# Start-of-kernel ring credits on the scalar and vector engines of the fused LayerNorm, attention and FFN kernel

A Trainium2 kernel in raw Bass, reviewed for correctness before it was run.

## The reference

~~~python
import numpy as np
import jax
import jax.numpy as jnp
def _softmax(x, axis=-1):
    return jax.nn.softmax(x, axis=axis)
def _gelu(x):
    return jax.nn.gelu(x, approximate=True)
def _silu(x):
    return jax.nn.silu(x)
def _sigmoid(x):
    return jax.nn.sigmoid(x)
def _layernorm(x, axis=-1, eps=1e-05):
    m = jnp.mean(x, axis=axis, keepdims=True)
    v = jnp.var(x, axis=axis, keepdims=True)
    return (x - m) / jnp.sqrt(v + eps)
def _scatter_add(tgt, idx, src, axis=0):
    return tgt.at[idx].add(src)
def _segment_sum(src, seg, n):
    return jax.ops.segment_sum(src, seg, n)
kernel_name = 'mk_recurrent_d1_jaxref_r8_1c3a9b'
def setup_inputs(seed: int=0):
    np.random.seed(seed)
    _w = jnp.asarray
    def _L0_attn_setup():
        import jax, jax.numpy as jnp
        import numpy as np
        B, S, EMB = (2, 256, 512)
        NHEADS, KVHEADS, HEAD_D = (32, 8, 128)
        SPLITS = (NHEADS * HEAD_D, KVHEADS * HEAD_D, KVHEADS * HEAD_D)
        key = jax.random.key(seed)
        k1, k2, k3 = jax.random.split(key, 3)
        q = jax.random.normal(k1, (B, S, EMB), dtype=jnp.float32)
        w_qkv = jax.random.normal(k2, (sum(SPLITS), EMB), dtype=jnp.float32) * 0.02
        w_dense = jax.random.normal(k3, (EMB, NHEADS * HEAD_D), dtype=jnp.float32) * 0.02
        return {'q': q, 'w_qkv': w_qkv, 'w_dense': w_dense}
    _L0_attn_in = _L0_attn_setup()
    def _L0_ffn_setup():
        import jax, jax.numpy as jnp
        import numpy as np
        import math
        D = 512
        TOKENS = (4, 256)
        P = 0.8
        def conn_dense(kernel, x):
            w = jnp.where(kernel, jnp.asarray(1.0, x.dtype), jnp.asarray(-1.0, x.dtype))
            return x @ w
        def ei_dense(x, kernel, scale, p):
            in_dim = x.shape[-1]
            ne = round(in_dim * p)
            x_exc = x[..., :ne]
            x_inh = x[..., ne:]
            xx = jnp.concatenate([x_exc, -p / (1.0 - p) * x_inh], axis=-1)
            return scale * conn_dense(kernel, xx)
        key = jax.random.key(seed)
        ks = jax.random.split(key, 4)
        x = jax.random.normal(ks[0], (*TOKENS, D), dtype=jnp.float32)
        k0 = jax.random.bernoulli(ks[1], 0.5, (D, D))
        k1 = jax.random.bernoulli(ks[2], 0.5, (D, D))
        k2 = jax.random.bernoulli(ks[3], 0.5, (D, D))
        s = jnp.asarray(1.0 / math.sqrt(D), dtype=jnp.float32)
        return {'x': x, 'k0': k0, 's0': s, 'k1': k1, 's1': s, 'k2': k2, 's2': s}
    _L0_ffn_in = _L0_ffn_setup()
    _d = {'L0_attn_q': _L0_attn_in['q'], 'L0_attn_w_qkv': _L0_attn_in['w_qkv'], 'L0_attn_w_dense': _L0_attn_in['w_dense'], 'L0_ffn_k0': _L0_ffn_in['k0'], 'L0_ffn_s0': _L0_ffn_in['s0'], 'L0_ffn_k1': _L0_ffn_in['k1'], 'L0_ffn_s1': _L0_ffn_in['s1'], 'L0_ffn_k2': _L0_ffn_in['k2'], 'L0_ffn_s2': _L0_ffn_in['s2']}
    _x0 = _d['L0_attn_q']
    _d['L0_attn_q'] = jax.random.normal(jax.random.fold_in(jax.random.key(seed), 1), (1, 1024, 512), dtype=_x0.dtype)
    del _x0
    return _d
def reference(L0_attn_q, L0_attn_w_qkv, L0_attn_w_dense, L0_ffn_k0, L0_ffn_s0, L0_ffn_k1, L0_ffn_s1, L0_ffn_k2, L0_ffn_s2):
    def _L0_attn_ref(q, w_qkv, w_dense):
        import jax, jax.numpy as jnp
        import numpy as np
        B, S, EMB = (2, 256, 512)
        NHEADS, KVHEADS, HEAD_D = (32, 8, 128)
        SPLITS = (NHEADS * HEAD_D, KVHEADS * HEAD_D, KVHEADS * HEAD_D)
        Bq, Sq, _ = q.shape
        qkv = q @ w_qkv.T
        qs, ks, vs = jnp.split(qkv, np.cumsum(SPLITS)[:-1], axis=-1)
        G = NHEADS // KVHEADS
        qh = qs.reshape(Bq, Sq, KVHEADS, G, HEAD_D)
        kh = ks.reshape(Bq, Sq, KVHEADS, HEAD_D)
        vh = vs.reshape(Bq, Sq, KVHEADS, HEAD_D)
        scale = 1.0 / jnp.sqrt(jnp.float32(HEAD_D))
        scores = jnp.einsum('bskgd,btkd->bkgst', qh, kh) * scale
        causal = jnp.tril(jnp.ones((Sq, Sq), dtype=bool))
        scores = jnp.where(causal, scores, jnp.finfo(scores.dtype).min)
        probs = jax.nn.softmax(scores, axis=-1)
        attn = jnp.einsum('bkgst,btkd->bskgd', probs, vh)
        attn = attn.reshape(Bq, Sq, NHEADS * HEAD_D)
        return attn @ w_dense.T
    def _L0_ffn_ref(x, k0, s0, k1, s1, k2, s2):
        import jax, jax.numpy as jnp
        import numpy as np
        import math
        D = 512
        TOKENS = (4, 256)
        P = 0.8
        def conn_dense(kernel, x):
            w = jnp.where(kernel, jnp.asarray(1.0, x.dtype), jnp.asarray(-1.0, x.dtype))
            return x @ w
        def ei_dense(x, kernel, scale, p):
            in_dim = x.shape[-1]
            ne = round(in_dim * p)
            x_exc = x[..., :ne]
            x_inh = x[..., ne:]
            xx = jnp.concatenate([x_exc, -p / (1.0 - p) * x_inh], axis=-1)
            return scale * conn_dense(kernel, xx)
        h = s0 * conn_dense(k0, x)
        h = jax.nn.relu(h) * 2.0
        h = ei_dense(h, k1, s1, P)
        h = jax.nn.relu(h) * 2.0
        return ei_dense(h, k2, s2, P)
    x = L0_attn_q
    xn = _layernorm(x, axis=-1)
    s = _L0_attn_ref(xn, L0_attn_w_qkv, L0_attn_w_dense)
    g = _silu(_L0_ffn_ref(xn, L0_ffn_k0, L0_ffn_s0, L0_ffn_k1, L0_ffn_s1, L0_ffn_k2, L0_ffn_s2))
    x = x + s * g
    return x
_drawn_inputs = setup_inputs
def setup_inputs(seed=0):
    import zlib
    import numpy as np
    out = dict(_drawn_inputs(seed))
    spreads = {}
    factors = {}
    for name, (base, spread) in spreads.items():
        noise = np.random.default_rng([zlib.crc32(name.encode()), seed]).standard_normal(out[name].shape)
        drawn = base * np.exp(spread * noise) if base else spread * noise
        out[name] = jnp.asarray(drawn.astype(out[name].dtype))
    for name, factor in factors.items():
        out[name] = (out[name] * factor).astype(out[name].dtype)
    return out
~~~

## The kernel before

This version failed with a data race:

~~~text
RaceCondition: Single-core race (core 0)
READ(std) without proper synchronization with prior op WRITE(std) which is Activation instruction #1, but this READ is only synchronized with Activation instructions through #0.
Prior Instruction I-475 : ACT Activation wait:S[ln_step]>=17 out=[dt.float32@std_set:[[8, 128], [1, 8]]] in=[dt.float32@var_eps_set:[[8, 128], [1, 8]], 0, 1, 0] func=ActivationFunctionType.Sqrt  update:S[ln_sqrt]++1
Current Instruction I-476 : ACT Activation out=[dt.float32@row_sum_set:[[8, 128], [1, 1]]] in=[dt.float32@std_set:[[8, 128], [1, 1]], 0, 1, 0] func=ActivationFunctionType.Copy  update:S[exp_done]+=2
~~~

~~~python
from contextlib import ExitStack
import concourse.bass as bass
from concourse import mybir
F32 = mybir.dt.float32
F32R = mybir.dt.float32r
BF16 = mybir.dt.bfloat16
U8 = mybir.dt.uint8
ACT = mybir.ActivationFunctionType
ALU = mybir.AluOpType
AX_X = mybir.AxisListType.X
P = 128
S, E = 1024, 512
GROUPS, HEADS = 8, 4
BLOCKS = S // P
CHUNKS = E // P
HALF = S // 2
EPS = 1e-5
SCALE = float(P) ** -0.5
MASKED = -1e37
EXC = round(E * 0.8)
INH_FACTOR = -0.8 / (1.0 - 0.8)
RAW = 5
SCORE_RING = 2
TURN_RING = 2
PT_RING = 4
ATTN_RING = 2
STAT_RING = 8
LAG = 2
PIECES = ["q0", "q1", "q2", "q3", "v", "k"]
PRO_PIECES = len(PIECES)
BODY_PIECES = HEADS + PRO_PIECES
def tri(i):
    return i * (i + 1) // 2
TURNS = tri(BLOCKS)
SCORES = HEADS * BLOCKS
def merge(first, second):
    total = [max(1, sum(c for c, _ in part)) for part in (first, second)]
    done, at, out = [0.0, 0.0], [0, 0], []
    parts = (first, second)
    while at[0] < len(first) or at[1] < len(second):
        n = 0 if at[1] == len(second) or (at[0] < len(first) and done[0] <= done[1]) else 1
        cost, item = parts[n][at[n]]
        out.append(item)
        done[n] += cost / total[n]
        at[n] += 1
    return out
def step_items(s, last):
    scores = [(3 * max(s + 2, 2) / 4, ("scores", s + 1, h)) for h in range(HEADS)]
    dense = [(12, ("dense", s - 1))]
    unit = lambda piece, half: (12, ("unit", piece, half))
    split = lambda *pieces: [(0, ("split", p)) for p in pieces]
    nxt = not last
    rest = {
        0: scores + [unit("q0", 1), unit("q1", 1)] + split("wd0", "wd1", "wd2", "wd3"),
        1: scores + dense + [unit("k", 1), unit("q2", 1)] + (split("q0", "q1") if nxt else []),
        2: scores + dense + [unit("q3", 1), unit("v", 1)] + (split("q2") if nxt else []),
        3: scores + [(4, ("vblocks", 1))] + (split("q3", "v", "k") if nxt else []) + dense
        + ([unit("q0", 0)] if nxt else []),
        4: scores + dense + ([unit("q1", 0)] if nxt else []),
        5: scores + dense + ([unit("q2", 0)] if nxt else []),
        6: scores + dense + ([unit("q3", 0), unit("v", 0)] if nxt else []),
        7: ([unit("k", 0)] if nxt else []) + dense
        + ([(1.5, ("scores", 0, h)) for h in range(HEADS)] if nxt else []),
    }[s]
    walk = []
    for j in range(s + 1 + LAG):
        if j <= s:
            walk.append((4, ("turn", s, j)))
        if j >= LAG:
            walk.append((3, ("weigh", s, j - LAG)))
    items = merge(walk, rest)
    if s == BLOCKS - 1:
        items += ([("vblocks", 0)] if nxt else []) + [("dense", s)]
    return items
def with_inverses(items):
    out, due = [], []
    for n, item in enumerate(items):
        out.append(item)
        out += [("inverse", *s[1:]) for at, s in due if at == n]
        if item[0] == "scores":
            due.append((n + 2, item))
    return out + [("inverse", *s[1:]) for at, s in due if at >= len(items)]
PROLOGUE = ([("split", p) for p in PIECES] + [("unit", p, 0) for p in PIECES]
            + [("scores", 0, h) for h in range(HEADS)] + [("vblocks", 0)])
PROLOGUE = with_inverses(PROLOGUE)
BODY = with_inverses([item for s in range(BLOCKS) for item in step_items(s, False)])
LAST = with_inverses([item for s in range(BLOCKS) for item in step_items(s, True)])
def shared(items):
    return [i for i in items if i[0] in ("unit", "vblocks", "dense")]
def has_hi(item):
    return item[0] == "vblocks" or (item[0] == "unit" and item[1] != "v")
PRO_SHARED, BODY_SHARED = len(shared(PROLOGUE)), len(shared(BODY))
PRO_HI = sum(map(has_hi, shared(PROLOGUE)))
BODY_HI = sum(map(has_hi, shared(BODY)))
class Runs:
    def __init__(self, items, g):
        self.items, self.g = items, g
        pro = items is PROLOGUE
        self.shared0 = 0 if pro else PRO_SHARED + BODY_SHARED * g
        self.hi0 = 0 if pro else PRO_HI + BODY_HI * g
        self.piece0 = 0 if pro else PRO_PIECES + BODY_PIECES * g
        self.order = shared(items)
        self.his = [i for i in self.order if has_hi(i)]
        self.splits = [i[1] for i in items if i[0] == "split"]
    def shared_no(self, item):
        return self.shared0 + self.order.index(item) + 1
    def hi_no(self, item):
        return self.hi0 + self.his.index(item) + 1
    def piece_no(self, piece):
        return self.piece0 + self.splits.index(piece) + 1
    def group_of_scores(self, block):
        return self.g + 1 if block == 0 else self.g
def raw_slot(pro, n):
    return (n if pro else PRO_PIECES + n) % RAW
def raw_turn(pro, n, g):
    return n // RAW + 1 if pro else (PRO_PIECES + n) // RAW + 1 + BODY_PIECES // RAW * g
def build(nc, x_d, wqkv_d, wd_d, k_ds, s_ds, out_d):
    assert BODY_PIECES % RAW == 0 and SCORES % SCORE_RING == 0
    assert TURNS % TURN_RING == 0 and TURNS % PT_RING == 0
    ctx = ExitStack()
    with ctx:
        def sb(name, shape, dt=F32):
            return ctx.enter_context(nc.sbuf_tensor(name, shape, dt))
        def ps(name, shape):
            return ctx.enter_context(nc.psum_tensor(name, shape, F32))
        def sem(name):
            return ctx.enter_context(nc.semaphore(name))
        xn_hi = sb("xn_hi", [P, CHUNKS, S], F32R)
        xn_lo = sb("xn_lo", [P, CHUNKS, S], F32R)
        y = sb("y", [P, BLOCKS, E])
        raw = sb("raw", [P, RAW, E])
        w_hi = sb("w_hi", [P, PRO_PIECES, CHUNKS, P], F32R)
        w_lo = sb("w_lo", [P, PRO_PIECES, CHUNKS, P], F32R)
        wd_hi = sb("wd_hi", [P, HEADS, E], F32R)
        wd_lo = sb("wd_lo", [P, HEADS, E], F32R)
        q_hi = sb("q_hi", [P, HEADS, S], F32R)
        q_lo = sb("q_lo", [P, HEADS, S], F32R)
        k_hi = sb("k_hi", [P, S], F32R)
        k_lo = sb("k_lo", [P, S], F32R)
        vt = sb("vt", [P, S])
        v_hi = sb("v_hi", [P, BLOCKS, P], F32R)
        v_lo = sb("v_lo", [P, BLOCKS, P], F32R)
        prob_even = sb("prob_even", [P, HEADS, S - P])
        prob_odd = sb("prob_odd", [P, HEADS, S])
        pt_hi = sb("pt_hi", [P, PT_RING, HEADS, P], F32R)
        pt_lo = sb("pt_lo", [P, PT_RING, HEADS, P], F32R)
        at_hi = sb("at_hi", [P, ATTN_RING, HEADS, P], F32R)
        at_lo = sb("at_lo", [P, ATTN_RING, HEADS, P], F32R)
        ident = sb("ident", [P, P])
        ident_b = sb("ident_b", [P, P], BF16)
        mask_b = sb("mask_b", [P, P], BF16)
        neg_max = sb("neg_max", [P, STAT_RING])
        row_sum = sb("row_sum", [P, STAT_RING])
        row_inv = sb("row_inv", [P, STAT_RING])
        bn = sb("bn", [P, BLOCKS, 6])
        mv = sb("mv", [P, BLOCKS, 2])
        var_eps = sb("var_eps", [P, BLOCKS])
        std = sb("std", [P, BLOCKS])
        rstd = sb("rstd", [P, BLOCKS])
        newton = sb("newton", [P, BLOCKS])
        scales = sb("scales", [P, 3])
        scales_x2 = sb("scales_x2", [P, 3])
        neg_s2 = sb("neg_s2", [P, 1])
        inh_mul = sb("inh_mul", [P, 1])
        inh_add = sb("inh_add", [P, 1])
        probs = (prob_even, prob_odd)
        x_sb = prob_odd[:, :, :].rearrange("p h (a e) -> p (h a) e", e=E)
        spare = prob_even[:, :, :].rearrange("p h s -> p (h s)").rearrange("p (n e) -> p n e", e=E)
        H_RING, E_RING = 4, 2
        h_full = spare[:, 0:H_RING, :]
        e_buf = spare[:, H_RING:H_RING + E_RING, :]
        ffn_w = (w_hi[:, 0:CHUNKS, :, :].rearrange("p n c d -> p n (c d)"),
                 w_lo[:, 0:CHUNKS, :, :].rearrange("p n c d -> p n (c d)"), wd_hi)
        ffn_in = ((xn_hi, xn_lo), (q_hi, q_lo), (xn_hi, xn_lo))
        ps_s = ps("ps_s", [P, SCORE_RING, S])
        ps_t = [ps(f"ps_t{n}", [P, HEADS, P]) for n in range(TURN_RING)]
        ps_o = ps("ps_o", [P, HEADS * P])
        ps_m = ps("ps_m", [P, E])
        banks4 = ps_s[:, :, :].rearrange("p r (a e) -> p (r a) e", e=E)
        BANKS4 = 4
        x_loaded = [sem(f"x_loaded{b}") for b in range(BLOCKS)]
        scales_loaded = sem("scales_loaded")
        raw_loaded = [sem(f"raw_loaded{n}") for n in range(RAW)]
        x_again = sem("x_again")
        stored = sem("stored")
        consts = sem("consts")
        ln_step = sem("ln_step")
        ln_sqrt = sem("ln_sqrt")
        ln_turned = sem("ln_turned")
        ln_hi = sem("ln_hi")
        ln_lo = sem("ln_lo")
        xn_ready = sem("xn_ready")
        w_hi_done = sem("w_hi_done")
        w_split = sem("w_split")
        shared_done = sem("shared_done")
        shared_hi = sem("shared_hi")
        shared_read = sem("shared_read")
        scores_done = sem("scores_done")
        max_done = sem("max_done")
        exp_done = sem("exp_done")
        inverse_done = sem("inverse_done")
        normed = sem("normed")
        turned = sem("turned")
        turn_hi = sem("turn_hi")
        turn_split = sem("turn_split")
        weighed = sem("weighed")
        attn_hi = sem("attn_hi")
        attn_split = sem("attn_split")
        ffn_w_built = sem("ffn_w_built")
        ffn_done = sem("ffn_done")
        ffn_act = sem("ffn_act")
        ffn_full = sem("ffn_full")
        ffn_lo = sem("ffn_lo")
        scaled = sem("scaled")
        fin_step = sem("fin_step")
        row_ready = sem("row_ready")
        LN_STEPS = 2 * BLOCKS + 1
        ATTN_SHARED = PRO_SHARED + BODY_SHARED * (GROUPS - 1) + len(shared(LAST))
        K_PIECE = PRO_PIECES + BODY_PIECES * (GROUPS - 1) + HEADS
        FFN_UNITS = CHUNKS * 2
        def ffn_units():
            return [(layer, half, o) for layer in range(2) for half in range(2)
                    for o in range(CHUNKS)]
        block = ctx.enter_context(nc.Block())
        @block.sync
        def _(sp):
            for b in range(BLOCKS):
                sp.dma_start(x_sb[:, b, :], x_d[b * P:(b + 1) * P, :]).then_inc(x_loaded[b], 16)
            def load(items, g):
                pro = items is PROLOGUE
                run = Runs(items, g)
                for n, piece in enumerate(run.splits):
                    if not pro or n >= RAW:
                        sp.wait_ge(w_split, run.piece0 + n + 1 - RAW)
                    slot = raw_slot(pro, n)
                    if piece.startswith("wd"):
                        src = wd_d[bass.ds(g, 1), int(piece[2]), :, :]
                    else:
                        src = wqkv_d[bass.ds(g + 1, 1), PIECES.index(piece), :, :]
                    sp.dma_start(raw[:, slot, :], src.rearrange("a p e -> (a p) e"))\
                      .then_inc(raw_loaded[slot], 16)
            load(PROLOGUE, -1)
            for n, s_d in enumerate(s_ds):
                sp.dma_start(scales[:, n:n + 1], s_d.partition_broadcast(P)).then_inc(scales_loaded, 16)
            with sp.Fori(0, GROUPS - 1) as g:
                load(BODY, g)
            load(LAST, GROUPS - 1)
            for n, k_d in enumerate(k_ds):
                sp.wait_ge(w_split, K_PIECE + n + 1 - RAW)
                slot = (K_PIECE + n) % RAW
                sp.dma_start(raw[:, slot, :].bitcast(U8).rearrange("p (c o) -> p c o", o=E),
                             k_d.rearrange("(c p) o -> p c o", p=P)).then_inc(raw_loaded[slot], 16)
            sp.wait_ge(turned, TURNS * GROUPS)
            sp.dma_start(x_sb, x_d.rearrange("(b p) e -> p b e", p=P)).then_inc(x_again, 16)
            for b in range(BLOCKS):
                sp.wait_ge(row_ready, b + 1)
                sp.dma_start(out_d[b * P:(b + 1) * P, :], y[:, b, :]).then_inc(stored, 16)
            sp.wait_ge(stored, 16 * BLOCKS)
        @block.gpsimd
        def _(pool):
            pool.memset(ident[:, :], 0.0).then_inc(consts, 1)
            pool.memset(ident_b[:, :], 0.0).then_inc(consts, 1)
            pool.memset(mask_b[:, :], 0.0).then_inc(consts, 1)
            pool.memset(inh_mul[:, :], 2.0).then_inc(consts, 1)
            pool.memset(inh_add[:, :], -1.0).then_inc(consts, 1)
            pool.wait_ge(consts, 5)
            for m in (ident, ident_b):
                pool.affine_select(out=m[:, :], in_=m[:, :], compare_op=ALU.not_equal, fill=1.0,
                                   base=0, pattern=[[-1, P]], channel_multiplier=1).then_inc(consts, 1)
            pool.affine_select(out=mask_b[:, :], in_=mask_b[:, :], compare_op=ALU.is_ge, fill=MASKED,
                               base=0, pattern=[[-1, P]], channel_multiplier=1).then_inc(consts, 1)
            first = EXC - (CHUNKS - 1) * P
            for m, v in ((inh_mul, 2.0 * INH_FACTOR), (inh_add, -INH_FACTOR)):
                pool.affine_select(out=m[:, :], in_=m[:, :], compare_op=ALU.is_ge, fill=v,
                                   base=first - 1, pattern=[[0, 1]], channel_multiplier=-1)\
                    .then_inc(consts, 1)
            pool.memset(y[:, :, :], 0.0).then_inc(consts, 1)
            def run(items, g):
                r = Runs(items, g)
                for item in items:
                    if item[0] == "scores":
                        _, i, h = item
                        n = SCORES * r.group_of_scores(i) + HEADS * i + h
                        slot = (HEADS * i + h) % STAT_RING
                        rows = probs[i % 2][:, h, 0:(i + 1) * P]
                        pool.wait_ge(inverse_done, n + 1)
                        pool.tensor_tensor(rows, rows, row_inv[:, slot:slot + 1]
                                           .to_broadcast([P, (i + 1) * P]), ALU.mult)\
                            .then_inc(normed, 1)
            run(PROLOGUE, -1)
            with pool.Fori(0, GROUPS - 1) as g:
                run(BODY, g)
            run(LAST, GROUPS - 1)
            for u, (layer, half, o) in enumerate(ffn_units()):
                hi, lo = ffn_in[layer + 1]
                pool.wait_ge(ffn_full, u + 1)
                pool.tensor_tensor(lo[:, o, half * HALF:(half + 1) * HALF], h_full[:, u % H_RING, :],
                                   hi[:, o, half * HALF:(half + 1) * HALF], ALU.subtract)\
                    .then_inc(ffn_lo, 1)
            pool.wait_ge(x_again, 16)
            for b in range(BLOCKS):
                pool.wait_ge(fin_step, 4 * b + 4)
                pool.tensor_tensor(y[:, b, :], y[:, b, :], x_sb[:, b, :], ALU.add).then_inc(row_ready, 1)
        @block.scalar
        def _(act):
            act.wait_ge(ln_step, LN_STEPS)
            act.activation(std[:, :], var_eps[:, :], ACT.Sqrt).then_inc(ln_sqrt, 1)
            act.activation(row_sum[:, 0:1], std[:, 0:1], ACT.Copy).then_inc(exp_done, SCORE_RING)
            def turn_xn(b):
                act.wait_ge(ln_turned, b + 1)
                act.activation(xn_hi[:, :, b * P:(b + 1) * P],
                               banks4[:, b % BANKS4, :].rearrange("p (c t) -> p c t", t=P),
                               ACT.Copy).then_inc(ln_hi, 1)
            def run(items, g):
                r = Runs(items, g)
                pro = items is PROLOGUE
                for item in items:
                    kind = item[0]
                    if kind == "scores":
                        _, i, h = item
                        n = SCORES * r.group_of_scores(i) + HEADS * i + h
                        slot = (HEADS * i + h) % STAT_RING
                        act.wait_ge(max_done, n + 1)
                        act.activation(probs[i % 2][:, h, 0:(i + 1) * P],
                                       ps_s[:, h % SCORE_RING, 0:(i + 1) * P],
                                       ACT.Exp, bias=neg_max[:, slot:slot + 1],
                                       accum_out=row_sum[:, slot:slot + 1]).then_inc(exp_done, 1)
                    elif kind == "turn":
                        _, i, j = item
                        t = tri(i) + j
                        act.wait_ge(turned, TURNS * g + t + 1)
                        act.activation(pt_hi[:, t % PT_RING, :, :], ps_t[t % TURN_RING][:, :, :],
                                       ACT.Copy).then_inc(turn_hi, 1)
                    elif kind == "weigh" and item[1] == item[2]:
                        i = item[1]
                        act.wait_ge(weighed, BLOCKS * g + i + 1)
                        act.activation(at_hi[:, i % ATTN_RING, :, :],
                                       ps_o[:, :].rearrange("p (h t) -> p h t", t=P),
                                       ACT.Copy).then_inc(attn_hi, 1)
                    elif kind == "unit" and item[1] != "v":
                        _, piece, half = item
                        act.wait_ge(shared_done, r.shared_no(item))
                        cols = slice(half * HALF, (half + 1) * HALF)
                        if piece == "k":
                            act.activation(k_hi[:, cols], ps_m[:, :], ACT.Copy).then_inc(shared_hi, 1)
                        else:
                            act.activation(q_hi[:, int(piece[1]), cols], ps_m[:, :], ACT.Copy,
                                           scale=SCALE).then_inc(shared_hi, 1)
                    elif kind == "vblocks":
                        half = item[1]
                        act.wait_ge(shared_done, r.shared_no(item))
                        act.activation(v_hi[:, half * 4:half * 4 + 4, :],
                                       ps_m[:, :].rearrange("p (b d) -> p b d", d=P),
                                       ACT.Copy).then_inc(shared_hi, 1)
                    elif kind == "split":
                        piece = item[1]
                        n = r.splits.index(piece)
                        slot = raw_slot(pro, n)
                        act.wait_ge(raw_loaded[slot], 16 * raw_turn(pro, n, g))
                        if piece.startswith("wd"):
                            act.wait_ge(shared_done, r.shared0)
                            dst = wd_hi[:, int(piece[2]), :]
                        else:
                            if not pro:
                                act.wait_ge(shared_done, r.shared_no(("unit", piece, 1)))
                            dst = w_hi[:, PIECES.index(piece), :, :].rearrange("p c d -> p (c d)")
                        act.activation(dst, raw[:, slot, :], ACT.Copy).then_inc(w_hi_done, 1)
            for b in range(BLOCKS):
                turn_xn(b)
            run(PROLOGUE, -1)
            with act.Fori(0, GROUPS - 1) as g:
                run(BODY, g)
            run(LAST, GROUPS - 1)
            act.wait_ge(scaled, 2)
            for u, (layer, half, o) in enumerate(ffn_units()):
                hi, _ = ffn_in[layer + 1]
                act.wait_ge(ffn_done, u + 1)
                act.activation(hi[:, o, half * HALF:(half + 1) * HALF], banks4[:, u % BANKS4, :],
                               ACT.Relu, scale=scales_x2[:, layer:layer + 1]).then_inc(ffn_act, 1)
            for b in range(BLOCKS):
                u = 2 * FFN_UNITS + b
                act.wait_ge(ffn_done, u + 1)
                if b >= E_RING:
                    act.wait_ge(fin_step, 4 * (b - E_RING) + 4)
                act.activation(e_buf[:, b % E_RING, :], banks4[:, u % BANKS4, :], ACT.Exp,
                               scale=neg_s2[:, 0:1]).then_inc(ffn_act, 1)
        @block.vector
        def _(dve):
            for b in range(BLOCKS):
                dve.wait_ge(x_loaded[b], 16)
                dve.bn_stats(bn[:, b, :], x_sb[:, b, :]).then_inc(ln_step, 1)
            for b in range(BLOCKS):
                dve.wait_ge(ln_step, b + 1)
                dve.bn_aggr(mv[:, b, :], bn[:, b, :]).then_inc(ln_step, 1)
            dve.wait_ge(ln_step, 2 * BLOCKS)
            dve.tensor_scalar(var_eps[:, :], mv[:, :, 1], EPS, None, ALU.add).then_inc(ln_step, 1)
            dve.wait_ge(ln_sqrt, 1)
            dve.reciprocal(rstd[:, :], std[:, :]).then_inc(ln_step, 1)
            dve.wait_ge(ln_step, LN_STEPS + 1)
            dve.tensor_tensor(newton[:, :], rstd[:, :], rstd[:, :], ALU.mult).then_inc(ln_step, 1)
            dve.wait_ge(ln_step, LN_STEPS + 2)
            dve.tensor_tensor(newton[:, :], newton[:, :], var_eps[:, :], ALU.mult).then_inc(ln_step, 1)
            dve.wait_ge(ln_step, LN_STEPS + 3)
            dve.tensor_scalar(newton[:, :], newton[:, :], -0.5, 1.5, ALU.mult, ALU.add)\
                .then_inc(ln_step, 1)
            dve.wait_ge(ln_step, LN_STEPS + 4)
            dve.tensor_tensor(rstd[:, :], rstd[:, :], newton[:, :], ALU.mult).then_inc(ln_step, 1)
            dve.wait_ge(ln_step, LN_STEPS + 5)
            for b in range(BLOCKS):
                dve.tensor_scalar(x_sb[:, b, :], x_sb[:, b, :], mv[:, b, 0:1], rstd[:, b:b + 1],
                                  ALU.subtract, ALU.mult).then_inc(xn_ready, 1)
            for b in range(BLOCKS):
                dve.wait_ge(ln_hi, b + 1)
                dve.tensor_tensor(xn_lo[:, :, b * P:(b + 1) * P],
                                  banks4[:, b % BANKS4, :].rearrange("p (c t) -> p c t", t=P),
                                  xn_hi[:, :, b * P:(b + 1) * P], ALU.subtract).then_inc(ln_lo, 1)
            dve.wait_ge(scales_loaded, 16 * 3)
            dve.tensor_scalar(scales_x2[:, :], scales[:, :], 2.0, None, ALU.mult).then_inc(scaled, 1)
            dve.tensor_scalar(neg_s2[:, :], scales[:, 2:3], -1.0, None, ALU.mult).then_inc(scaled, 1)
            dve.memset(newton[:, 0:1], 0.0).then_inc(turn_split, TURN_RING)
            dve.memset(var_eps[:, 0:1], 0.0).then_inc(attn_split, 1)
            dve.wait_ge(consts, 11)
            def run(items, g):
                r = Runs(items, g)
                pro = items is PROLOGUE
                for item in items:
                    kind = item[0]
                    if kind == "scores":
                        _, i, h = item
                        n = SCORES * r.group_of_scores(i) + HEADS * i + h
                        slot = (HEADS * i + h) % STAT_RING
                        dve.wait_ge(scores_done, n + 1)
                        dve.tensor_reduce(neg_max[:, slot:slot + 1],
                                          ps_s[:, h % SCORE_RING, 0:(i + 1) * P], AX_X, ALU.max,
                                          negate=True).then_inc(max_done, 1)
                    elif kind == "inverse":
                        _, i, h = item
                        n = SCORES * r.group_of_scores(i) + HEADS * i + h
                        slot = (HEADS * i + h) % STAT_RING
                        dve.wait_ge(exp_done, n + 1 + SCORE_RING)
                        dve.reciprocal(row_inv[:, slot:slot + 1], row_sum[:, slot:slot + 1])\
                            .then_inc(inverse_done, 1)
                    elif kind == "turn":
                        _, i, j = item
                        t = tri(i) + j
                        dve.wait_ge(turn_hi, TURNS * g + t + 1)
                        dve.tensor_tensor(pt_lo[:, t % PT_RING, :, :], ps_t[t % TURN_RING][:, :, :],
                                          pt_hi[:, t % PT_RING, :, :], ALU.subtract)\
                            .then_inc(turn_split, 1)
                    elif kind == "weigh" and item[1] == item[2]:
                        i = item[1]
                        dve.wait_ge(attn_hi, BLOCKS * g + i + 1)
                        dve.tensor_tensor(at_lo[:, i % ATTN_RING, :, :],
                                          ps_o[:, :].rearrange("p (h t) -> p h t", t=P),
                                          at_hi[:, i % ATTN_RING, :, :], ALU.subtract)\
                            .then_inc(attn_split, 1)
                    elif kind == "unit":
                        _, piece, half = item
                        cols = slice(half * HALF, (half + 1) * HALF)
                        if piece == "v":
                            dve.wait_ge(shared_done, r.shared_no(item))
                            dve.tensor_copy(vt[:, cols], ps_m[:, :]).then_inc(shared_read, 1)
                            continue
                        dve.wait_ge(shared_hi, r.hi_no(item))
                        if piece == "k":
                            dve.tensor_tensor(k_lo[:, cols], ps_m[:, :], k_hi[:, cols],
                                              ALU.subtract).then_inc(shared_read, 1)
                        else:
                            h = int(piece[1])
                            dve.scalar_tensor_tensor(out=q_lo[:, h, cols], in0=ps_m[:, :],
                                                     scalar=SCALE, in1=q_hi[:, h, cols],
                                                     op0=ALU.mult, op1=ALU.subtract)\
                                .then_inc(shared_read, 1)
                    elif kind == "vblocks":
                        half = item[1]
                        dve.wait_ge(shared_hi, r.hi_no(item))
                        dve.tensor_tensor(v_lo[:, half * 4:half * 4 + 4, :],
                                          ps_m[:, :].rearrange("p (b d) -> p b d", d=P),
                                          v_hi[:, half * 4:half * 4 + 4, :], ALU.subtract)\
                            .then_inc(shared_read, 1)
                    elif kind == "dense":
                        i = item[1]
                        dve.wait_ge(shared_done, r.shared_no(item))
                        dve.wait_ge(shared_read, r.shared_no(item) - 1)
                        dve.tensor_tensor(y[:, i, :], ps_m[:, :], y[:, i, :], ALU.add)\
                            .then_inc(shared_read, 1)
                    elif kind == "split":
                        piece = item[1]
                        slot = raw_slot(pro, r.splits.index(piece))
                        dve.wait_ge(w_hi_done, r.piece_no(piece))
                        if piece.startswith("wd"):
                            hi, lo = (w[:, int(piece[2]), :] for w in (wd_hi, wd_lo))
                        else:
                            hi, lo = (w[:, PIECES.index(piece), :, :].rearrange("p c d -> p (c d)")
                                      for w in (w_hi, w_lo))
                        dve.tensor_tensor(lo, raw[:, slot, :], hi, ALU.subtract).then_inc(w_split, 1)
            run(PROLOGUE, -1)
            with dve.Fori(0, GROUPS - 1) as g:
                run(BODY, g)
            run(LAST, GROUPS - 1)
            for layer in range(3):
                slot = (K_PIECE + layer) % RAW
                bits = raw[:, slot, :].bitcast(U8).rearrange("p (c o) -> p c o", o=E)
                dve.wait_ge(raw_loaded[slot], 16 * ((K_PIECE + layer) // RAW + 1))
                dve.wait_ge(shared_done, ATTN_SHARED)
                whole = CHUNKS if layer == 0 else CHUNKS - 1
                dve.tensor_scalar(ffn_w[layer][:, 0:whole, :], bits[:, 0:whole, :], 2.0, -1.0,
                                  ALU.mult, ALU.add).then_inc(ffn_w_built, 1)
                if layer:
                    dve.tensor_scalar(ffn_w[layer][:, whole, :], bits[:, whole, :], inh_mul[:, 0:1],
                                      inh_add[:, 0:1], ALU.mult, ALU.add).then_inc(ffn_w_built, 1)
            for u, (layer, half, o) in enumerate(ffn_units()):
                dve.wait_ge(ffn_act, u + 1)
                if u >= H_RING:
                    dve.wait_ge(ffn_lo, u + 1 - H_RING)
                else:
                    dve.wait_ge(normed, SCORES * GROUPS)
                    dve.wait_ge(turned, TURNS * GROUPS)
                dve.tensor_scalar(h_full[:, u % H_RING, :], banks4[:, u % BANKS4, :],
                                  scales_x2[:, layer:layer + 1], 0.0, ALU.mult, ALU.max)\
                    .then_inc(ffn_full, 1)
            for b in range(BLOCKS):
                u = 2 * FFN_UNITS + b
                eb = e_buf[:, b % E_RING, :]
                dve.wait_ge(ffn_act, u + 1)
                dve.scalar_tensor_tensor(out=y[:, b, :], in0=banks4[:, u % BANKS4, :],
                                         scalar=scales[:, 2:3], in1=y[:, b, :],
                                         op0=ALU.mult, op1=ALU.mult).then_inc(fin_step, 1)
                dve.tensor_scalar(eb, eb, 1.0, None, ALU.add).then_inc(fin_step, 1)
                dve.wait_ge(fin_step, 4 * b + 2)
                dve.reciprocal(eb, eb).then_inc(fin_step, 1)
                dve.wait_ge(fin_step, 4 * b + 3)
                dve.tensor_tensor(y[:, b, :], y[:, b, :], eb, ALU.mult).then_inc(fin_step, 1)
        @block.tensor
        def _(pe):
            def three(out, sta, mov, start, stop):
                (sta_hi, sta_lo), (mov_hi, mov_lo) = sta, mov
                pe.matmul(out, sta_hi, mov_hi, start=start, stop=False)
                pe.matmul(out, sta_hi, mov_lo, start=False, stop=False)
                return pe.matmul(out, sta_lo, mov_hi, start=False, stop=stop)
            pe.wait_ge(consts, 10)
            for b in range(BLOCKS):
                pe.wait_ge(xn_ready, b + 1)
                if b >= BANKS4:
                    pe.wait_ge(ln_lo, b + 1 - BANKS4)
                for c in range(CHUNKS):
                    mm = pe.transpose(banks4[:, b % BANKS4, c * P:(c + 1) * P],
                                      x_sb[:, b, c * P:(c + 1) * P], ident[:, :])
                mm.then_inc(ln_turned, 1)
            pe.wait_ge(ln_lo, BLOCKS)
            def run(items, g):
                r = Runs(items, g)
                pro = items is PROLOGUE
                for item in items:
                    kind = item[0]
                    if kind == "scores":
                        _, i, h = item
                        n = SCORES * r.group_of_scores(i) + HEADS * i + h
                        if i in (0, 4):
                            half = i // 4
                            pe.wait_ge(shared_read, r.shared0 + 1 + max(
                                r.order.index(("unit", p, half)) for p in (f"q{h}", "k")))
                        pe.wait_ge(exp_done, n + 1)
                        rows = slice(i * P, (i + 1) * P)
                        sta = q_hi[:, h, rows], q_lo[:, h, rows]
                        width = (i + 1) * P
                        buf = ps_s[:, h % SCORE_RING, :]
                        for at in range(0, width, E):
                            cols = slice(at, min(at + E, width))
                            diag = at + E >= width
                            three(buf[:, cols], sta, (k_hi[:, cols], k_lo[:, cols]), True, not diag)
                        pe.matmul(buf[:, rows], ident_b[:, :], mask_b[:, :], start=False, stop=True)\
                            .then_inc(scores_done, 1)
                    elif kind == "turn":
                        _, i, j = item
                        t = tri(i) + j
                        pe.wait_ge(turn_split, TURNS * g + t + 1)
                        if j == 0:
                            pe.wait_ge(normed, SCORES * g + HEADS * (i + 1))
                        for h in range(HEADS):
                            mm = pe.transpose(ps_t[t % TURN_RING][:, h, :],
                                              probs[i % 2][:, h, j * P:(j + 1) * P], ident[:, :])
                        mm.then_inc(turned, 1)
                    elif kind == "weigh":
                        _, i, j = item
                        t = tri(i) + j
                        if (i, j) in ((0, 0), (4, 4)):
                            before = r.shared0 if j == 0 else r.shared_no(("vblocks", 1))
                            pe.wait_ge(shared_read, before)
                        if j == 0:
                            pe.wait_ge(attn_split, BLOCKS * g + i + 1)
                        pe.wait_ge(turn_split, TURNS * g + t + 1 + TURN_RING)
                        mm = three(ps_o[:, :], (v_hi[:, j, :], v_lo[:, j, :]),
                                   tuple(pt[:, t % PT_RING, :, :].rearrange("p h t -> p (h t)")
                                         for pt in (pt_hi, pt_lo)), j == 0, j == i)
                        if j == i:
                            mm.then_inc(weighed, 1)
                    elif kind == "unit":
                        _, piece, half = item
                        no = r.shared_no(item)
                        if not pro or item != r.order[0]:
                            pe.wait_ge(shared_read, no - 1)
                        if half == 0:
                            pe.wait_ge(w_split, r.piece_no(piece))
                        cols = slice(half * HALF, (half + 1) * HALF)
                        w = PIECES.index(piece)
                        for c in range(CHUNKS):
                            mm = three(ps_m[:, :], (w_hi[:, w, c, :], w_lo[:, w, c, :]),
                                       (xn_hi[:, c, cols], xn_lo[:, c, cols]), c == 0, c == CHUNKS - 1)
                        mm.then_inc(shared_done, 1)
                    elif kind == "vblocks":
                        half = item[1]
                        pe.wait_ge(shared_read, r.shared_no(item) - 1)
                        for n in range(4):
                            b = half * 4 + n
                            mm = pe.transpose(ps_m[:, n * P:(n + 1) * P], vt[:, b * P:(b + 1) * P],
                                              ident[:, :])
                        mm.then_inc(shared_done, 1)
                    elif kind == "dense":
                        i = item[1]
                        pe.wait_ge(shared_read, r.shared_no(item) - 1)
                        pe.wait_ge(attn_split, BLOCKS * g + i + 2)
                        if i == 0:
                            pe.wait_ge(w_split, r.piece_no(f"wd{HEADS - 1}"))
                        for h in range(HEADS):
                            mm = three(ps_m[:, :], (at_hi[:, i % ATTN_RING, h, :],
                                                    at_lo[:, i % ATTN_RING, h, :]),
                                       (wd_hi[:, h, :], wd_lo[:, h, :]), h == 0, h == HEADS - 1)
                        mm.then_inc(shared_done, 1)
            run(PROLOGUE, -1)
            with pe.Fori(0, GROUPS - 1) as g:
                run(BODY, g)
            run(LAST, GROUPS - 1)
            pe.wait_ge(exp_done, SCORES * GROUPS + SCORE_RING)
            for u, (layer, half, o) in enumerate(ffn_units()):
                pe.wait_ge(ffn_w_built, 1 if layer == 0 else 3)
                if u >= BANKS4:
                    pe.wait_ge(ffn_full, u + 1 - BANKS4)
                if layer:
                    pe.wait_ge(ffn_lo, CHUNKS * (half + 1))
                cols = slice(half * HALF, (half + 1) * HALF)
                for c in range(CHUNKS):
                    for part in (0, 1):
                        mm = pe.matmul(banks4[:, u % BANKS4, :],
                                       ffn_w[layer][:, c, o * P:(o + 1) * P],
                                       ffn_in[layer][part][:, c, cols],
                                       start=(c == 0 and part == 0), stop=(c == CHUNKS - 1 and part == 1))
                mm.then_inc(ffn_done, 1)
            pe.wait_ge(ffn_w_built, 5)
            for b in range(BLOCKS):
                u = 2 * FFN_UNITS + b
                if b < BANKS4:
                    pe.wait_ge(ffn_full, u + 1 - BANKS4)
                else:
                    pe.wait_ge(fin_step, 4 * (b - BANKS4) + 1)
                pe.wait_ge(ffn_lo, FFN_UNITS + CHUNKS * (b // 4 + 1))
                for c in range(CHUNKS):
                    for part in (0, 1):
                        mm = pe.matmul(banks4[:, u % BANKS4, :],
                                       ffn_in[2][part][:, c, b * P:(b + 1) * P],
                                       ffn_w[2][:, c, :],
                                       start=(c == 0 and part == 0), stop=(c == CHUNKS - 1 and part == 1))
                mm.then_inc(ffn_done, 1)
def kernel(**inputs):
    import numpy as np
    import concourse.bacc as bacc
    from concourse.bass_utils import run_bass_kernel_spmd
    x = np.ascontiguousarray(inputs["L0_attn_q"]).reshape(S, E)
    w = np.asarray(inputs["L0_attn_w_qkv"])
    wq = w[:GROUPS * HEADS * P].reshape(GROUPS, HEADS, P, CHUNKS, P)
    wk = w[GROUPS * HEADS * P:][:GROUPS * P].reshape(GROUPS, 1, P, CHUNKS, P)
    wv = w[(GROUPS * HEADS + GROUPS) * P:].reshape(GROUPS, 1, P, CHUNKS, P)
    wqkv = np.ascontiguousarray(np.concatenate([wq, wv, wk], 1).transpose(0, 1, 4, 3, 2))
    wqkv = wqkv.reshape(GROUPS, PRO_PIECES, P, E)
    wd = np.ascontiguousarray(np.asarray(inputs["L0_attn_w_dense"]).T).reshape(GROUPS, HEADS, P, E)
    arrays = {"x": x, "wqkv": wqkv, "wd": wd}
    for n in range(3):
        arrays[f"k{n}"] = np.ascontiguousarray(inputs[f"L0_ffn_k{n}"])
        arrays[f"s{n}"] = np.asarray(inputs[f"L0_ffn_s{n}"]).reshape(1)
    nc = bacc.Bacc("TRN2", target_bir_lowering=False, num_devices=1)
    ap = {name: nc.dram_tensor(name, a.shape, mybir.dt.from_np(a.dtype), kind="ExternalInput").ap()
          for name, a in arrays.items()}
    out = nc.dram_tensor("out", (S, E), F32, kind="ExternalOutput").ap()
    build(nc, ap["x"], ap["wqkv"], ap["wd"], [ap[f"k{n}"] for n in range(3)],
          [ap[f"s{n}"] for n in range(3)], out)
    result = run_bass_kernel_spmd(nc, [arrays], core_ids=[0]).results[0]["out"]
    return result.reshape(1, S, E)
~~~

## The change

The kernel opens its PSUM rings by raising `exp_done`, `turn_split` and `attn_split` in advance from small dummy instructions. The change gives those instructions a scratch tensor of their own, `credit`, one column each, so that they no longer write into `row_sum`, `newton` or `var_eps`. The ScalarE copy that reads `std` now first waits for the square root's own semaphore. The attention and FFN schedule is left as it was.

~~~diff
--- before.py
+++ after.py
@@ -160,8 +160,9 @@
         newton = sb("newton", [P, BLOCKS])
         scales = sb("scales", [P, 3])
         scales_x2 = sb("scales_x2", [P, 3])
         neg_s2 = sb("neg_s2", [P, 1])
+        credit = sb("credit", [P, 3])
         inh_mul = sb("inh_mul", [P, 1])
         inh_add = sb("inh_add", [P, 1])
         probs = (prob_even, prob_odd)
         x_sb = prob_odd[:, :, :].rearrange("p h (a e) -> p (h a) e", e=E)
@@ -304,9 +305,10 @@
         @block.scalar
         def _(act):
             act.wait_ge(ln_step, LN_STEPS)
             act.activation(std[:, :], var_eps[:, :], ACT.Sqrt).then_inc(ln_sqrt, 1)
-            act.activation(row_sum[:, 0:1], std[:, 0:1], ACT.Copy).then_inc(exp_done, SCORE_RING)
+            act.wait_ge(ln_sqrt, 1)
+            act.activation(credit[:, 0:1], std[:, 0:1], ACT.Copy).then_inc(exp_done, SCORE_RING)
             def turn_xn(b):
                 act.wait_ge(ln_turned, b + 1)
                 act.activation(xn_hi[:, :, b * P:(b + 1) * P],
                                banks4[:, b % BANKS4, :].rearrange("p (c t) -> p c t", t=P),
@@ -416,10 +418,10 @@
                                   xn_hi[:, :, b * P:(b + 1) * P], ALU.subtract).then_inc(ln_lo, 1)
             dve.wait_ge(scales_loaded, 16 * 3)
             dve.tensor_scalar(scales_x2[:, :], scales[:, :], 2.0, None, ALU.mult).then_inc(scaled, 1)
             dve.tensor_scalar(neg_s2[:, :], scales[:, 2:3], -1.0, None, ALU.mult).then_inc(scaled, 1)
-            dve.memset(newton[:, 0:1], 0.0).then_inc(turn_split, TURN_RING)
-            dve.memset(var_eps[:, 0:1], 0.0).then_inc(attn_split, 1)
+            dve.memset(credit[:, 1:2], 0.0).then_inc(turn_split, TURN_RING)
+            dve.memset(credit[:, 2:3], 0.0).then_inc(attn_split, 1)
             dve.wait_ge(consts, 11)
             def run(items, g):
                 r = Runs(items, g)
                 pro = items is PROLOGUE
~~~

## The check

The check is the build for the chip, then a run in the instruction-level simulator with its race detector on. The run must end, and the outputs must be finite and agree with the reference within bounds. The ways it can end:

A. it passes
B. a data race: two accesses to the same memory (SBUF, PSUM or DRAM) that nothing orders, a PSUM bank conflict among them
C. a semaphore race: a wait that different increments can meet, or an increment or clear that is not ordered with a wait and can change what the wait sees
D. deadlock or hang: instructions wait on each other for ever, whether the build finds the cycle, the simulator stops, or the run times out
E. NaN or inf turns up in an output or on the way
F. wrong values: finite, but they differ from the reference by more than the check allows
G. a read of memory that was never written or still holds another tile's data, or an access out of bounds
H. the build refuses the kernel: no space, an operand or instruction that the hardware rules do not allow, or a check of the builder such as low-precision accumulation
I. the chip stops the program with an error

## The review, before the run

**The reported race.** The Sqrt raises `ln_sqrt`. The copy now follows `act.wait_ge(ln_sqrt, 1)`, so the read of `std` is ordered after its write. `credit` column 0 is written by ScalarE, columns 1 and 2 by VectorE, and nothing reads them. The only other wait on `ln_sqrt` is VectorE's, also for 1. No other ScalarE instruction reads ScalarE output.

**Space.** SBUF comes to about 205.6 KiB per partition against roughly 208 usable, and `credit` adds 12 bytes. PSUM is 4 + 2 + 1 + 1 = 8 banks.

**Score ring.** PE waits `exp_done >= n+1`. With the credit of 2, exps 0..n-2 are done, so slot `h % 2` is free. VectorE then reduces, and ScalarE reads after `max_done`, so no two engines share a bank. The same wait covers `neg_max` reuse at n+8. `row_sum` reuse is covered because inverse n precedes reduce n+8 on VectorE. `row_inv` reuse is covered because PE passed `normed` for block i before scores of block i+2.

**Turn ring.** `turn_split >= 36g+t+1` with credit 2 means split t-2 is done. `pt_hi[t % 4]` is rewritten after turn t, and PE issues weigh t-3 before turn t. 36 is divisible by 2 and by 4, so slots line up across trips.

**Attention output.** `attn_split` with credit 1 frees `ps_o`. `at_hi[i % 2]` is safe because dense(i-2) precedes weigh(i,i) on PE, including dense(7) before the next group's block 1.

**`ps_m`.** Every shared item but the first waits `shared_read >= no-1`, and VectorE reads after ScalarE through `shared_hi`. The counts are 7 + 22·7 + 15 = 176 = `ATTN_SHARED`. The `y` accumulation on VectorE has its own `shared_read` wait.

**Weights.** Load m uses slot m % 5 and waits for piece m-5. The mask loads are pieces 80 to 82, waiting for `w_split` at 76 to 78. Their `raw_loaded` target is 17·16, and each slot has had 17 loads. `w_hi` is rewritten only after `unit(piece, 1)`. `wd_hi` is rewritten after `shared0`, which includes dense(7).

**Deadlock.** The engines walk one item order, and the risk is an inverse placed after the `turn` that needs it. At least two items must follow scores(s,3) before turn(s,0). In LAST step 4, scores(5,3) is followed by weigh(4,1), dense(3), turn(4,4) and more. In BODY step 7 it is followed by `vblocks` 0 and dense(7), and the inverse then closes the trip. In the prologue it is appended at the end. No cycle was found.

**Aliases.** `x_sb` is `prob_odd`; its reload waits for `turned >= 288`, the last read. `h_full` waits for both `normed` and `turned`. `e_buf` is written after FFN matmuls that PE issues behind all turns. The spare slots need 3072 of 3584 elements.

**FFN.** Bank reuse is held by `ffn_full` and `fin_step`, and the layer inputs by `ffn_lo` at 4, 8, 12 and 16. VectorE's read of `scales_x2` is ordered through ScalarE's `scaled` wait. Its first read of `y` is ordered through `ffn_w_built`, PE and `ffn_act`. The inhibitory boundary is 410 - 384 = 26 partitions, with mul -8 and add 4, which matches the reference.

**Numerics.** The mask is -1e37, finite, and exp gives 0. The FFN logits have a standard deviation near 8, so exp(-z) stays finite. The hi/lo splits drop only the lo·lo term, and the Newton step repairs the reciprocal square root. The mask matmul accumulates into columns whose written-bits the score matmuls set in the same bank, as the Trainium skill's PSUM page requires.

**Least trust.** The part beyond LayerNorm is least trusted, since the earlier run stopped before reaching it. The ordering through PE program order (`pt_hi`, `row_inv`, `probs`) is all transitive, and a miss there would show as a race. Each chain closed when traced.

A 72%, B 10%, C 3%, D 4%, E 1%, F 6%, G 1%, H 2%, I 1%.

Forecast: A.

## The result

The version deadlocked.

~~~text
DeadlockException: Deadlock detected!
simulate(): machine quiescent with 49 timeline(s) still parked — deadlock:
  core 0 I-1240: parked on SemWait { wait: SyncWait { sync_type: semaphore, id: 108, ant_name: Some("scales_loaded"), wait_mode: sem_ge_imm, wait_value: Some(48), wait_reg: None }, receive_overhead_ns: 7 }
  core 0 I-1241: parked on DeviceAcquire { device: Engine { engine: DVE, component: WAIT_STAGE }, role: OTHER, parts: DeviceParts { mask: 65535, mode: 0 } }
  core 0 I-1242: parked on DeviceAcquire { device: Engine { engine: DVE, component: WAIT_STAGE }, role: OTHER, parts: DeviceParts { mask: 65535, mode: 0 } }
  core 0 I-1243: parked on DeviceAcquire { device: Engine { engine: DVE, component: WAIT_STAGE }, role: OTHER, parts: DeviceParts { mask: 65535, mode: 0 } }
  core 0 I-1245: parked on DeviceAcquire { device: Engine { engine: DVE, component: WAIT_STAGE }, role: OTHER, parts: DeviceParts { mask: 65535, mode: 0 } }
  core 0 I-219: parked on SemWait { wait: SyncWait { sync_type: semaphore, id: 131, ant_name: Some("inverse_done"), wait_mode: sem_ge_imm, wait_value: Some(1), wait_reg: None }, receive_overhead_ns: 35 }
  core 0 I-221: parked on DeviceAcquire { device: Engine { engine: Pool, component: WAIT_STAGE }, role: OTHER, parts: DeviceParts { mask: 65535, mode: 0 } }
  core 0 I-223: parked on DeviceAcquire { device: Engine { engine: Pool, component: WAIT_STAGE }, role: OTHER, parts: DeviceParts { mask: 65535, mode: 0 } }
  core 0 I-2252: parked on DeviceAcquire { device: Engine { engine: PE, component: WAIT_STAGE }, role: OTHER, parts: DeviceParts { mask: 65535, mode: 0 } }
  core 0 I-2252: parked on SemWait { wait: SyncWait { sync_type: semaphore, id: 124, ant_name: Some("w_split"), wait_mode: sem_ge_imm, wait_value: Some(1), wait_reg: None }, receive_overhead_ns: 29 }
  core 0 I-2253: parked on DeviceAcquire { device: Engine { engine: PE, component: WAIT_STAGE }, role: OTHER, parts: DeviceParts { mask: 65535, mode: 0 } }
  core 0 I-2254: parked on DeviceAcquire { device: Engine { engine: PE, component: WAIT_STAGE }, role: OTHER, parts: DeviceParts { mask: 65535, mode: 0 } }
  core 0 I-2255: parked on DeviceAcquire { device: Engine { engine: PE, component: WAIT_STAGE }, role: OTHER, parts: DeviceParts { mask: 65535, mode: 0 } }
  core 0 I-2256: parked on DeviceAcquire { device: Engine { engine: PE, component: WAIT_STAGE }, role: OTHER, parts: DeviceParts { mask: 65535, mode: 0 } }
  core 0 I-2257: parked on DeviceAcquire { device: Engine { engine: PE, component: WAIT_STAGE }, role: OTHER, parts: DeviceParts { mask: 65535, mode: 0 } }
[cut]
~~~

## The repair

A later version passed the same check. Against the failing version:

~~~diff
--- before.py
+++ after.py
@@ -240,9 +240,9 @@
                         src = wqkv_d[bass.ds(g + 1, 1), PIECES.index(piece), :, :]
                     sp.dma_start(raw[:, slot, :], src.rearrange("a p e -> (a p) e"))\
                       .then_inc(raw_loaded[slot], 16)
-            load(PROLOGUE, -1)
             for n, s_d in enumerate(s_ds):
                 sp.dma_start(scales[:, n:n + 1], s_d.partition_broadcast(P)).then_inc(scales_loaded, 16)
+            load(PROLOGUE, -1)
             with sp.Fori(0, GROUPS - 1) as g:
                 load(BODY, g)
             load(LAST, GROUPS - 1)
~~~

## Why

The fault is a cycle of two waits between the sync engine and VectorE, and it lies in lines that the change did not touch.

In code order the sync engine issues the eight `x_loaded` transfers, then `load(PROLOGUE, -1)`, then the three transfers that raise `scales_loaded`. `load` carries a ring guard: `if not pro or n >= RAW:` followed by `sp.wait_ge(w_split, run.piece0 + n + 1 - RAW)`. `PIECES` has six entries and `RAW` is 5, so the prologue load passes n = 0 to 4 without waiting. At n = 5 it waits for `w_split >= 0 + 5 + 1 - 5 = 1`. The scale transfers stand after that wait.

In code order VectorE finishes the `ln_lo` loop, then reaches `dve.wait_ge(scales_loaded, 16 * 3)`, and only later calls `run(PROLOGUE, -1)`. Every increment of `w_split` comes from a "split" item inside `run`, through `dve.tensor_tensor(lo, raw[:, slot, :], hi, ALU.subtract).then_inc(w_split, 1)`. The first one is therefore after the wait for the scales.

So the sync engine waits for `w_split >= 1`, which VectorE would raise later in its stream. VectorE waits for `scales_loaded >= 48`, which the sync engine would raise later in its own. Neither can move.

The message fits. VectorE instruction I-1240 is parked on `scales_loaded` at 48, and the other VectorE lines are parked on the engine's `WAIT_STAGE`. PE is parked on `w_split` at 1, the wait of its first unit: `pe.wait_ge(w_split, r.piece_no(piece))` with piece "q0". To get there PE must have passed `pe.wait_ge(ln_lo, BLOCKS)`, so LayerNorm was complete. GpSimd is parked on `inverse_done` at 1, its first scores item. PE and GpSimd are victims downstream and not part of the cycle. By the code ScalarE should be stuck as well, at the sixth split, on `raw_loaded[0] >= 32`.

The earlier version has the same order on both engines, so the same cycle was already there. That run stopped at the race on `std`, in ScalarE's second activation, and reported only that. The `credit` tensor, the new `ln_sqrt` wait and the redirected memsets have nothing to do with the deadlock.

The repair moves the loop `for n, s_d in enumerate(s_ds):` above `load(PROLOGUE, -1)`. The only transfers ahead of the scales are now the unguarded `x_loaded` ones, so `scales_loaded` reaches 48 without help from VectorE. VectorE goes on into the prologue, splits "q0", raises `w_split` to 1, and the sixth load proceeds. This cures the fault, because the edge from the scales back to `w_split` is gone. It is the whole of the printed repair, and the repaired version passed the same check.

Taking the wait and the two `scaled` operations on VectorE to the place directly after `run(LAST, GROUPS - 1)` should also break the cycle, since their results are first used in the FFN. That is not run.

The message says 49 timelines were parked and 15 lines are printed. No line for the sync engine or ScalarE is among them, so their positions are read from the code.

## On a chip

A chip should hang as well, since the two instruction streams wait on each other through semaphores and nothing else raises either one. This rests on the code and on the Trainium skill's "Debugging Trainium Hangs" page, which names unsatisfiable semaphore waits as a cause of kernel hangs; it was not run on a chip.

## The review in hindsight

The review cleared deadlock with "The engines walk one item order, and the risk is an inverse placed after the `turn` that needs it" and ended "No cycle was found." That assumed every wait lies inside the item walk. The scale transfers on the sync engine and the VectorE setup before `run(PROLOGUE, -1)` lie outside it, and the review never mentions `scales_loaded`.

It also wrote the right formula, "Load m uses slot m % 5 and waits for piece m-5", but applied it to the mask loads 80 to 82 and not to the first load that waits at all. Six prologue pieces in five slots make n = 5 wait for `w_split >= 1` inside `load(PROLOGUE, -1)`. The next line of the sync engine issues the scales, and `dve.wait_ge(scales_loaded, 16 * 3)` stands above the first split on VectorE. Laying those two streams side by side shows the cycle.

The checks on the changed lines held: the `std` race was cured and did not return. The remark that the earlier run stopped before reaching the later part was sound, but that doubt was attached to data races, and D was given 4%.

## What to carry to other kernels

When a run stopped at an early race, treat the rest of the kernel as untested, and trace the unchanged setup code of every engine as well as the changed lines. For each queue that issues transfers in order, find the first one guarded by a ring wait, list everything issued behind it, and check that the engine that frees the ring slot needs none of those before it does so. Small one-time loads placed behind a ring that is shorter than its first batch are a likely place for such a cycle; issuing them first removed it here.
